# A change to a kernel

A Trainium2 kernel in raw Bass. Each change is traced through the code before it is run; then its result is given, and at the end why.

## The inputs

The reference program's inputs, by name, type and shape:

~~~text
x: float32 [8, 64, 1024]
ctx_2048: float32 [8, 1601, 1024]
mask_BxSx4224_bf0: bool [8, 64, 2112]
L0_xattn_wq: float32 [1024, 1024]
L0_xattn_wk: float32 [1024, 1024]
L0_xattn_wv: float32 [1024, 1024]
L0_xattn_wo: float32 [1024, 1024]
L0_attn_w_qkv: float32 [3072, 1024]
L0_attn_w_out: float32 [1024, 1024]
L0_ffn_Wg: float32 [8, 1024, 1024]
L0_ffn_Wu: float32 [8, 1024, 1024]
L0_ffn_Wd: float32 [8, 1024, 1024]
L0_ffn_Wr: float32 [1024, 8]
L0_ffn_temperature: float32 [1]
~~~

## The kernel

This version passes the check below. Parts that the changes do not touch are left out, as marked.

~~~python
import concourse.bass as bass
from concourse import mybir
from contextlib import ExitStack
F32 = mybir.dt.float32
F32R = mybir.dt.float32r
BF16 = mybir.dt.bfloat16
I32 = mybir.dt.int32
ALU = mybir.AluOpType
ACT = mybir.ActivationFunctionType
AX = mybir.AxisListType
P = 128
B, QL, D, KV = 8, 64, 1024, 1601
C = D // P
# ... lines 14 to 17 left out
HALF = 512
UNIT = 2048
RING = 4
AHEAD = RING - 1
MORE_RAW = 2
KFULL = 3 * HALF
KREM = KV - KFULL
KTAIL = KREM + 1
# ... lines 26 to 28 left out
FULL, KEY_LAST, VALUE_LAST, BLOCK = "full", "key_last", "value_last", "block"
def attention_units():
    blocks = iter(range(C))
    def stretch(what, b, extra):
        for u in range(7):
            yield what, b, u
            if u == (4 if what == "keys" else 2) and extra:
                yield "block", None, next(blocks)
    units = list(stretch("keys", 0, True))
    for s in range(B):
        if s + 1 < B:
            units += stretch("keys", s + 1, s < 6)
        units += stretch("values", s, s == 0)
    assert next(blocks, None) is None
    return units
ATTENTION = attention_units()
U_Q, U_K = 0, 4
U_KEYS0 = 8
U_WO = U_KEYS0 + len(ATTENTION)
LATE = 6
HALVES = {("keys", 7, 3): 0, ("keys", 7, 5): 1, ("values", 6, 0): 2, ("values", 6, 2): 3, ("values", 6, 6): 4,
          ("values", 7, 1): 5}
U_QKV = U_WO + 4
# ... lines 52 to 55 left out
W_FFN = U_FFN - U_WO + W_WO
# ... lines 57 to 77 left out
def released():
    silent, table = 0, []
    def unit(sem, value):
        nonlocal silent
        if sem is None:
# ... lines 83 to 95 left out
    for what, b, u in ATTENTION:
        if what == "block":
            unit("block_ready", u + 1)
        elif what == "keys":
# ... lines 100 to 113 left out
def landing_slots():
    slots, counts, before, used, last = [], [], [], {}, {}
    for k in range(U_FFN + NE * PER_EXPERT):
        if U_KEYS0 <= k < U_WO:
            slot = (k - U_KEYS0) % (RING + MORE_RAW)
        else:
            slot = k % RING
        before.append(last.get(slot, -1))
        last[slot] = k
# ... lines 123 to 126 left out
class Steps:
    def __init__(self, engine, sem):
        self.engine, self.sem, self.n, self.k, self.i, self.per = engine, sem, 0, 0, 0, 0
# ... lines 130 to 132 left out
    def wait(self):
        self.engine.wait_ge(self.sem, self.n + self.k + self.per * self.i)
    def loop(self, i, per):
        self.n, self.k, self.i, self.per = self.n + self.k, 0, i, per
    def end(self, turns):
        assert self.k == self.per, (self.k, self.per)
        self.n, self.k, self.i, self.per = self.n + self.per * turns, 0, 0, 0
def perceiver_block(nc, x_d, ctx_d, keys_d, tail_d, w_d, wr_d, temp_d, ident_d, rope_d, route_d, count_d, out_d):
    with ExitStack() as ctx:
        def sb(name, shape, dt=F32):
            return ctx.enter_context(nc.sbuf_tensor(name, shape, dt))
        def sem(name):
            return ctx.enter_context(nc.semaphore(name))
        new_k_d = nc.dram_tensor("new_keys_t", (B, P, C * QL), F32).ap()
        x_mid_d = nc.dram_tensor("x_mid", (P, TT * D), F32).ap()
        x_norm_d = nc.dram_tensor("x_norm", (TOK, D), F32).ap()
        ps = ctx.enter_context(nc.psum_tensor("ps", [P, 8, HALF], F32))
        raw = sb("raw", [P, RING, UNIT])
        hi = sb("hi", [P, RING, UNIT], F32R)
        lo = sb("lo", [P, RING, UNIT], F32R)
        xq = sb("xq", [P, (B + 1) * C * QL])
        act_hi = sb("act_hi", [P, C, TOK], F32R)
        act_lo = sb("act_lo", [P, C, TOK], F32R)
        ident = sb("ident", [P, P])
        ident = ident[:, :]
        wr_hi = sb("wr_hi", [P, C, NE], F32R)
        wr_lo = sb("wr_lo", [P, C, NE], F32R)
        eps = sb("eps", [P, 1])
        stats = sb("stats", [P, TT, 2, 6])
        mv = sb("mv", [P, TT, 2])
        std = sb("std", [P, TT])
        rstd = sb("rstd", [P, TT])
        small = sb("small", [P, 15, TT * NE])
        item_w = sb("item_w", [P, TT, ITEMS])
        item_slot = sb("item_slot", [P, TT, ITEMS])
        meta = sb("meta", [P, 1 + MORE], I32)
        x = xq[:, 0:TT * D].rearrange("p (t d) -> p t d", t=TT)
        q = xq[:, :].rearrange("p (b c n) -> p b c n", b=B + 1, c=C)
        x_loaded = [sem(f"x_loaded{t}") for t in range(TT)]
        x_reloaded = sem("x_reloaded")
        x_mid_stored = sem("x_mid_stored")
        x_mid_loaded = [sem(f"x_mid_loaded{t}") for t in range(TT)]
        ident_loaded = sem("ident_loaded")
        router_loaded = sem("router_loaded")
        temp_loaded = sem("temp_loaded")
        landed = [sem(f"landed{s}") for s in range(RING + MORE_RAW)]
        new_landed = sem("new_landed")
        block_ready = sem("block_ready")
        block_copied = sem("block_copied")
        block_turned = sem("block_turned")
        new_v_copied = sem("new_v_copied")
        scaled_ready = sem("scaled_ready")
        new_p_ready = sem("new_p_ready")
        new_p_copied = sem("new_p_copied")
        early_copied = sem("early_copied")
        late_p_cleared = sem("late_p_cleared")
        late_ready = sem("late_ready")
        late_hi = sem("late_hi")
# ... lines 191 to 196 stand in the diff
        dve_step = sem("dve_step")
        eps_set = sem("eps_set")
        stats_ready = sem("stats_ready")
        std_ready = sem("std_ready")
        xn_ready = sem("xn_ready")
        ln_hi = sem("ln_hi")
        ln_turned = sem("ln_turned")
        ln_lo = sem("ln_lo")
        v_copied = sem("v_copied")
        kv_stored = [sem(f"kv_stored{s}") for s in range(2)]
        q_hi_done = sem("q_hi_done")
        q_split = sem("q_split")
        s_ready = sem("s_ready")
        lorow_ready = sem("lorow_ready")
        s_evac = sem("s_evac")
        negmax_ready = sem("negmax_ready")
        p_ready = sem("p_ready")
        pt_ready = sem("pt_ready")
        pt_hi_done = sem("pt_hi_done")
        pt_split = sem("pt_split")
        o_ready = sem("o_ready")
        rinv_ready = sem("rinv_ready")
        twice_built = sem("twice_built")
        o_norm = sem("o_norm")
        ot_ready = sem("ot_ready")
        ot_hi_done = sem("ot_hi_done")
        ot_split = sem("ot_split")
        tq_ready = sem("tq_ready")
        tq_evac = sem("tq_evac")
        hs_ready = sem("hs_ready")
        hs_used = sem("hs_used")
        hs_shifted = sem("hs_shifted")
        hs_exp = sem("hs_exp")
        hp_ready = sem("hp_ready")
        hpt_ready = sem("hpt_ready")
        hpt_evac = sem("hpt_evac")
        ho_ready = sem("ho_ready")
        ho_hi = sem("ho_hi")
        ho_split = sem("ho_split")
        wr_hi_done = sem("wr_hi_done")
        wr_split = sem("wr_split")
        logits_ready = sem("logits_ready")
# ... lines 239 to 273 left out
        with ExitStack() as phase:
# ... lines 275 to 279 left out
            new_v = pb("new_v", [P, TT, D])
# ... lines 281 to 294 left out
        with ExitStack() as phase:
            qk = pb("qk", [P, TT, 2 * D])
            sc = pb("head_scores", [P, 2, D])
# ... lines 298 to 305 left out
        with ExitStack() as phase:
            with ExitStack() as early:
                def eb(name, shape, dt=F32):
                    return early.enter_context(nc.sbuf_tensor(name, shape, dt))
                rows = eb("rows", [P, NT, D])
                y = eb("y", [P, NT, D])
                sel = eb("sel", [P, TT, CAP], BF16)
                token_w = eb("token_w", [P, TT, ITEMS, LIST], BF16)
                item_list = eb("item_list", [P, TT, LIST], BF16)
                listed = eb("listed", [P, NT, LIST])
                slot_token = eb("slot_token", [P, NT])
                slot_w = eb("slot_w", [P, NT])
                source = eb("source", [P, NT], I32)
                target = eb("target", [P, 2, NT], I32)
                target_w = eb("target_w", [P, NT])
                count_b = eb("count_b", [P, 3, P], BF16)
                member_b = eb("member_b", [P, TT * NE], BF16)
            pb("qk_space", [P, TT, 2 * D])
            h_hi = pb("h_hi", [P, C, H_COLS], F32R)
            h_lo = pb("h_lo", [P, C, H_COLS], F32R)
            pb("front_end", [P, 4 * D - 2 * C * H_COLS])
            count_c = pb("count_c", [P, 2 * P])
            earlier, ones = count_c[:, 0:P], count_c[:, P:2 * P]
            earlier_b, later_b, ones_b = (count_b[:, j, :] for j in range(3))
            route_c = pb("route_c", [P, ROUTE])
            places = route_c[:, 0:CAP]
            expert_ids = route_c[:, CAP:CAP + NE]
            earlier_expert = route_c[:, CAP + NE:CAP + NE + NE * NE]
            token_id, token_p, token_t = (route_c[:, CAP + NE + NE * NE + j * TT:CAP + NE + NE * NE + (j + 1) * TT]
                                          for j in range(3))
        gate_up = xq[:, 0:4 * CAP].rearrange("p (s j n) -> p s j n", s=2, j=2)
        spare = xq[:, TT * D:TT * D + 2 * TT * NE * NE].rearrange("p (s n) -> p s n", s=2)
        logits_t = xq[0:NE, TT * D:TT * D + TOK]
        xg = act_hi
        def xn_rows(n, t):
            if n == 2 and t >= 2:
                return qkt[:, :, :].rearrange("p (s c) n -> p s (c n)", s=2)[:, t - 2, :]
            return xn1[:, t, :] if n == 0 else xn2[:, t % 2, :]
        v = x
        free = released()
        release = {"gu_ready": gu_ready, "y_ready": y_ready, "out_ready": out_ready, "unit_used": unit_used,
                   "s_ready": s_ready, "o_ready": o_ready, "block_ready": block_ready}
        assert len(free) == U_FFN + NE * PER_EXPERT
        slots, counts, before = landing_slots()
        def raw_of(k):
            slot = slots[k] if k < len(slots) else k % RING
            return raw[:, slot, :] if slot < RING else raw_more[:, slot - RING, :]
        def landing(k):
            if k < len(slots):
# ... lines 355 to 366 stand in the diff
                if u < 6:
                    load(k, keys_d[b, u])
                    return
                whole = raw_of(k)[:, 0:C * (KTAIL + QL)]
                load(k, tail_d[b].rearrange("p c n -> p (c n)"), dst=whole[:, 0:C * KTAIL])
                if b == 0:
                    for j in range(2):
                        sp.wait_ge(kv_stored[j], 16 * 4)
                sp.dma_start(whole[:, C * KTAIL:], new_k_d[b]).then_inc(new_landed, 16)
            def load_values(k, b, u):
                if u < 6:
                    load(k, ctx_d[b, 2 * P * u:2 * P * (u + 1), :].rearrange("(p j) d -> p j d", j=2),
                         dst=raw_of(k).rearrange("p (j d) -> p j d", j=2))
                else:
                    load(k, ctx_d[b, KFULL:KV, :], dst=raw_of(k)[0:KREM, 0:D])
            def load_block(k, f):
                load(k, w_d[W_V + f // 2, :, (f % 2) * D:(f % 2 + 1) * D], dst=raw_of(k)[:, 0:D])
            for t in range(TT):
                sp.dma_start(x[:, t, :], x_d[t * P:(t + 1) * P, :]).then_inc(x_loaded[t], 16)
                if t == 0:
                    sp.dma_start(ident, ident_d).then_inc(ident_loaded, 16)
                if t == 1:
                    load(0, w_d[0])
            for k in range(1, RING):
                load(k, w_d[k])
            sp.dma_start(wr_raw[:, :, :], wr_d).then_inc(router_loaded, 16)
            sp.dma_start(temp, temp_d).then_inc(temp_loaded, 16)
            for k in range(RING, U_KEYS0):
                load(k, w_d[k])
            for n, (what, b, u) in enumerate(ATTENTION):
                if what == "keys":
                    load_keys(U_KEYS0 + n, b, u)
                elif what == "values":
                    load_values(U_KEYS0 + n, b, u)
                else:
                    load_block(U_KEYS0 + n, u)
            for k in range(RING):
                load(U_WO + k, w_d[W_WO + k])
            with sp.Fori(0, (U_FFN + NE * PER_EXPERT - U_WO) // RING - 1) as i:
                for k in range(RING):
                    load(U_WO + RING + k, w_d[4 * i + (W_WO + RING + k)], RING, i)
            sp.wait_ge(meta_ready, 1)
            more = sp.value_load(meta[0:1, 0:1], min_val=0, max_val=MORE)
            with sp.If(more > 0):
                with sp.Fori(0, more) as j:
                    e = sp.value_load(meta[0:1, bass.ds(j + 1, 1)], min_val=0, max_val=NE - 1)
                    for k in range(PER_EXPERT):
                        load(U_FFN + NE * PER_EXPERT + k, w_d[PER_EXPERT * e + (W_FFN + k)], PER_EXPERT, j)
            sp.wait_ge(scattered, 64 * NE + 16)
        @block.gpsimd
        def _(pool):
            for f in range(C):
# ... lines 419 to 424 stand in the diff
            pool.wait_ge(ot_split, B - LATE)
            pool.dma_start(rope_c[:, :], rope_d).then_inc(rope_loaded, 16)
            pool.wait_ge(xn_ready, 2 * TT)
            pool.dma_start(x_mid_d, xq[:, 0:TT * D]).then_inc(x_mid_stored, 16)
            pool.wait_ge(x_mid_stored, 16)
            for t in range(TT):
                pool.wait_ge(ho_ready, t + 1)
                pool.dma_start(x[:, t, :], x_mid_d[:, t * D:(t + 1) * D]).then_inc(x_mid_loaded[t], 16)
            pool.wait_ge(ho_split, TT)
            pool.dma_start(route_c[:, :], route_d).then_inc(route_loaded, 16)
            pool.dma_start(count_c[:, :], count_d).then_inc(count_loaded, 16)
            for t in range(TT):
                pool.wait_ge(xn_ready, 2 * TT + t + 1)
                pool.dma_start(x_norm_d[t * P:(t + 1) * P, :], xn_rows(2, t)).then_inc(x_norm_stored, 16)
            pool.dma_start(out_d.rearrange("(t p) d -> p t d", p=P), x[:, :, :]).then_inc(scattered, 16)
            def gather(e):
                pool.wait_ge(list_ready, e + 1)
                pool.sem_inc(pool_passed, 1)
                pool.wait_ge(x_norm_stored, 16 * TT)
                for n in range(NT):
                    pool.indirect_dma_start(rows[0:R, n, :], None, x_norm_d,
                                            bass.IndirectOffsetOnAxis(ap=source[0:R, n:n + 1], axis=0))\
                        .then_inc(gathered[n], 16)
            def scatter(e, parts=((0, 0), (0, 1), (1, 0), (1, 1))):
                for g, n in parts:
                    pool.wait_ge(y_done, 4 * e + (2 * g + n + 2))
                    pool.sem_inc(pool_passed, 1)
                    pool.wait_ge(scattered, 16)
                    pool.indirect_dma_start(out_d.rearrange("t (g d) -> (t g) d", g=2),
                                            bass.IndirectOffsetOnAxis(ap=target[0:R, g, n:n + 1], axis=0),
                                            y[0:R, n, g * HALF:(g + 1) * HALF], None, compute_op=ALU.add)\
                        .then_inc(scattered, 16)
            gather(0)
            for e in range(NE):
                if e + 1 < NE:
                    gather(e + 1)
                    scatter(e)
            scatter(NE - 1, ((0, 0), (0, 1), (1, 0)))
            pool.wait_ge(meta_ready, 1)
            more = pool.value_load(meta[0:1, 0:1], min_val=0, max_val=MORE)
            scatter(NE - 1, ((1, 1),))
            with pool.If(more > 0):
                with pool.Fori(0, more) as j:
                    gather(j + NE)
                    scatter(j + NE)
                    pool.wait_ge(scattered, 64 * j + (64 * (NE + 1) + 16))
        TURN_BANK = 2
        LIST_BANK = 5
        SUM_AT = (NCH - 8) * QL + 8
        FIRST_BANK = 7
        Y_BANK = (0, 2)
        GU_BANK = (0, 6)
        LN_BANK = 4
        LOGITS_BANK = 3
        LOGITS_T_BANK = 2
        TQ_BANK, S_BANK, HO_BANK = 2, 6, 4
        P_BANK = (6, 6, 2, 6)
        TAIL_AT = (NCH - 1 - 8) * QL
        BLOCK_BANK, LATE_BANK, NEW_V_BANK, NEW_P_BANK = 3, 3, 4, 5
        def scores_at(j, rows):
# ... lines 485 to 517 stand in the diff
                kind = kind_of(k)
                at, value = landing(k)
                act.wait_ge(at, 16 * (per // RING) * i + value)
                if kind == KEY_LAST:
                    act.wait_ge(new_landed, 16 * (ATTENTION[k - U_KEYS0][1] + 1))
                if used:
                    act.wait_ge(*used)
                elif k >= RING:
                    name, value = free[k - RING + per]
                    grows = free[k - RING + 2 * per][1] - value
                    act.wait_ge(release[name], grows * i + (value - grows) if per else value)
                if kind == KEY_LAST:
                    (hi_a, hi_b), (raw_a, raw_b) = tail_parts(hi, k), tail_parts(raw, k)
                    act.activation(hi_a, raw_a, ACT.Copy)
                    act.activation(hi_b, raw_b, ACT.Copy).then_inc(hi_done, 1)
                    return
                act.activation(part(hi, k, kind), part(raw, k, kind), ACT.Copy).then_inc(hi_done, 1)
            def deviation(n, t):
                act.wait_ge(stats_ready, TT * n + t + 1)
                act.activation(std[:, t:t + 1], mv[:, t, 1:2], ACT.Sqrt, bias=eps[:, 0:1]).then_inc(std_ready, 1)
            def transposed_hi(n, t):
                for h in range(2):
                    j = 2 * t + h
                    act.wait_ge(ln_turned, 2 * TT * n + j + 1)
                    act.activation(act_hi[:, 4 * h:4 * h + 4, t * P:(t + 1) * P],
                                   ps[:, LN_BANK + j % 4, :].rearrange("p (c n) -> p c n", c=4),
                                   ACT.Copy).then_inc(ln_hi, 1)
            def logits_copy(t):
                act.wait_ge(logits_summed, t + 1)
                act.activation(logits_t[:, t * P:(t + 1) * P], ps[0:NE, LOGITS_T_BANK, t * P:(t + 1) * P],
                               ACT.Copy).then_inc(logits_out, 1)
            def norm(n):
                for t in range(TT):
                    if t > 0:
                        transposed_hi(n, t - 1)
                    deviation(n, t)
                if n == 2:
                    logits_copy(0)
                    act.activation(small[:, 14, 29:30], eps[:, :], ACT.Exp).then_inc(y_done, 1)
                    logits_copy(1)
                transposed_hi(n, TT - 1)
            act.wait_ge(eps_set, 1)
# ... lines 560 to 576 left out
            def score_rows(s, j):
                at = j * HALF if j < 3 else KFULL - 1
                w = HALF if j < 3 else KTAIL + QL
# ... lines 580 to 620 left out
            def late(h):
                act.wait_ge(late_ready, h + 1)
                act.activation(half_tile(act_hi, h), ps[:, LATE_BANK, :].rearrange("p (c n) -> p c n", c=4),
# ... lines 624 to 633 left out
            def attention():
                copied = 0
                for n, (what, b, u) in enumerate(ATTENTION):
                    split(U_KEYS0 + n + AHEAD)
                    if n > 0 and ATTENTION[n - 1][0] == "block":
                        block_copy(ATTENTION[n - 1][2])
                    if what == "keys":
# ... lines 641 to 643 left out
                        if u == 0 and copied < blocks_before(n):
# ... lines 645 to 657 left out
                    elif what == "values":
# ... lines 659 to 664 left out
                        if u == 2 and copied < blocks_before(n):
# ... lines 666 to 673 left out
                    before_this = HALVES.get(ATTENTION[n - 1])
                    if before_this is not None:
                        late(before_this)
                assert copied == C
            for k in range(U_Q, U_KEYS0):
                split(k + AHEAD)
                if k == U_KEYS0 - 3:
# ... lines 681 to 684 left out
            split(U_WO + 3)
# ... lines 686 to 761 left out
                    act.wait_ge(rows_turned, 4 * e + (b + 1))
                    act.activation(xg[:, 2 * b:2 * b + 2, 0:CAP],
                                   ps[:, TURN_BANK + b, 0:2 * CAP].rearrange("p (c n) -> p c n", c=2),
                                   ACT.Copy).then_inc(xg_hi, 1)
            def item(e, u0, first, more):
                if first:
                    for k in range(AHEAD):
                        split(u0 + k, PER_EXPERT, e)
                    turned_hi(e)
                for k in range(PER_EXPERT):
                    if more or k + AHEAD < PER_EXPERT:
                        split(u0 + k + AHEAD, PER_EXPERT, e, used=(gu_ready, 8 * e + 1) if k == 0 else None)
                    if k < 8:
                        bank = GU_BANK[k % 2]
                        act.wait_ge(gu_ready, 8 * e + (k + 1))
                        if k >= 2:
                            act.wait_ge(h_split, 8 * e + (k - 1))
                        act.activation(gate_up[:, k % 2, :, :], ps[:, bank:bank + 2, CAP:2 * CAP],
                                       ACT.Copy).then_inc(gu_copied, 1)
                        act.wait_ge(gu_added, 8 * e + (k + 1))
                        act.activation(gate_up[:, k % 2, 0, :], gate_up[:, k % 2, 0, :], ACT.Silu).then_inc(silu_done, 1)
                    if k == 7 and more:
                        turned_hi(e + 1)
                    if k in (9, 11):
                        g = (k - 9) // 2
                        act.wait_ge(target_ready, e + 1)
                        for n in range(NT):
                            act.wait_ge(y_ready, 4 * e + (2 * g + n + 1))
                            act.activation(y[0:R, n, g * HALF:(g + 1) * HALF], ps[0:R, Y_BANK[g] + n, :], ACT.Copy,
                                           scale=target_w[0:R, n:n + 1]).then_inc(y_done, 1)
            turned_hi(0)
            act.wait_ge(scattered, 16)
            with act.Fori(0, NE - 1) as e:
                item(e, U_FFN, False, True)
            item(NE - 1, U_FFN, False, False)
            act.wait_ge(meta_ready, 1)
            more = act.value_load(meta[0:1, 0:1], min_val=0, max_val=MORE)
            with act.If(more > 0):
                with act.Fori(0, more) as j:
                    item(j + NE, U_FFN, True, False)
        @block.vector
        def _(dve):
# ... lines 804 to 815 stand in the diff
                steps.done(dve.bn_stats(stats[:, t, h, :], x[:, t, h * HALF:(h + 1) * HALF]))
            def moments(t, first=0):
                for h in range(first, 2):
                    half_stats(t, h)
                steps.wait()
                dve.bn_aggr(mv[:, t, :], stats[:, t, :, :].rearrange("p h n -> p (h n)")).then_inc(stats_ready, 1)
            def normalise(n, t):
                dve.wait_ge(std_ready, TT * n + t + 1)
                steps.done(dve.reciprocal(rstd[:, t:t + 1], std[:, t:t + 1]))
                steps.wait()
                if t >= 2 and n == 1:
                    dve.wait_ge(ln_turned, 2 * TT * n + 2 * (t - 2) + 2)
                dve.tensor_scalar(xn_rows(n, t), x[:, t, :], mv[:, t, 0:1], rstd[:, t:t + 1],
                                  ALU.subtract, ALU.mult).then_inc(xn_ready, 1)
            def transposed_lo(n, t):
                for h in range(2):
                    j = 2 * t + h
                    to = (slice(None), slice(4 * h, 4 * h + 4), slice(t * P, (t + 1) * P))
                    dve.wait_ge(ln_hi, 2 * TT * n + j + 1)
                    dve.tensor_tensor(act_lo[to], ps[:, LN_BANK + j % 4, :].rearrange("p (c n) -> p c n", c=4),
                                      act_hi[to], ALU.subtract).then_inc(ln_lo, 1)
            dve.memset(eps[:, :], EPS).then_inc(eps_set, 1)
            for t in range(2):
                dve.wait_ge(x_loaded[t], 16)
                moments(t)
            normalise(0, 0)
            normalise(0, 1)
            split(0)
            transposed_lo(0, 0)
            transposed_lo(0, 1)
            for t in range(2, TT):
                dve.wait_ge(x_loaded[t], 16)
                moments(t)
            normalise(0, 2)
            normalise(0, 3)
            split(1)
            transposed_lo(0, 2)
            transposed_lo(0, 3)
            split(2)
            dve.wait_ge(wr_hi_done, 1)
            dve.tensor_tensor(wr_lo[:, :, :], wr_raw[:, :, :], wr_hi[:, :, :], ALU.subtract).then_inc(wr_split, 1)
            def q_lo(s):
                dve.wait_ge(q_hi_done, s + 1)
                dve.tensor_tensor(qs[:, s % 2, :, QL:P], q[:, s, :, :], qs[:, s % 2, :, 0:QL],
                                  ALU.subtract).then_inc(q_split, 1)
            def score_add(s, j):
                rows = rows_of_step(s)
                w = HALF if j < 3 else KTAIL + QL
# ... lines 864 to 874 left out
            def weights_lo(s):
                for h, (a, e) in enumerate(((0, 8), (8, NCH - 1))):
                    dve.wait_ge(pt_hi_done, 2 * s + h + 1)
                    dve.tensor_tensor(pt[:, a:e, QL:P], ps[:, 4 + h, 0:(e - a) * QL].rearrange("p (k n) -> p k n", n=QL),
                                      pt[:, a:e, 0:QL], ALU.subtract).then_inc(pt_split, 1)
# ... lines 880 to 884 left out
            def turned_lo(s):
# ... lines 886 to 888 left out
                dve.tensor_tensor(act_lo[to], ps[:, 6, :].rearrange("p (c n) -> p c n", c=C), act_hi[to],
                                  ALU.subtract).then_inc(ot_split, 1)
            def late(h):
                dve.wait_ge(late_hi, h + 1)
                dve.tensor_tensor(half_tile(act_lo, h), ps[:, LATE_BANK, :].rearrange("p (c n) -> p c n", c=4),
                                  half_tile(act_hi, h), ALU.subtract).then_inc(late_split, 1)
            def attention():
                for n, (what, b, u) in enumerate(ATTENTION):
                    split(U_KEYS0 + n + AHEAD)
                    if what == "keys":
# ... lines 899 to 907 left out
                    elif what == "values":
# ... lines 909 to 916 left out
                    before_this = HALVES.get(ATTENTION[n - 1])
                    if before_this is not None:
# ... lines 919 to 925 left out
            for k in range(U_Q, U_KEYS0):
# ... lines 927 to 937 left out
                if k == U_KEYS0 - 2:
# ... lines 939 to 941 left out
            split(U_WO + 3)
# ... lines 943 to 969 left out
            def rope(g, t, i):
# ... lines 971 to 983 left out
                dve.tensor_tensor(qk[:, t, bass.ds(i * D + g * HALF, HALF)], a, b, ALU.add).then_inc(evacuated, 1)
# ... lines 985 to 992 left out
            def heads_scores(t):
# ... lines 994 to 1001 left out
                dve.tensor_tensor(s3, s3, hmx.unsqueeze(2).to_broadcast([P, H, DH]),
                                  ALU.subtract).then_inc(hs_shifted, 1)
# ... lines 1004 to 1012 left out
            def heads_out(t):
                dve.wait_ge(ho_hi, t + 1)
                to = [a[:, :, t * P:(t + 1) * P].rearrange("p c (b n) -> p b c n", b=2) for a in (act_lo, act_hi)]
                dve.tensor_tensor(to[0], ps[:, HO_BANK:HO_BANK + 2, :].rearrange("p b (c n) -> p b c n", c=C), to[1],
                                  ALU.subtract).then_inc(ho_split, 1)
# ... lines 1018 to 1058 left out
            dve.tensor_tensor(later_b, ones, earlier, ALU.subtract)
# ... lines 1060 to 1070 left out
            dve.scalar_tensor_tensor(out=sm(4), in0=sm(3), scalar=CENTER, in1=sm(8),
                                     op0=ALU.subtract, op1=ALU.max).then_inc(dist_ready, 1)
# ... lines 1073 to 1094 left out
            dep(dve.tensor_tensor(sm3(2), rank3, sm3(1), ALU.subtract))
# ... lines 1096 to 1118 left out
            def three_parts(items, rest):
                w = item_w[:, :, items]
                dep(dve.tensor_copy(token_w[:, :, items, 2], w))
                dep(dve.tensor_tensor(rest, w, token_w[:, :, items, 2], ALU.subtract))
                dep(dve.tensor_copy(token_w[:, :, items, 3], rest))
                dep(dve.tensor_tensor(token_w[:, :, items, 4], rest, token_w[:, :, items, 3], ALU.subtract))
# ... lines 1125 to 1138 left out
            def overflow():
# ... lines 1140 to 1150 left out
                for a in range(2):
                    steps.done(dve.tensor_scalar(over[:, a, :, :], item_slot[:, :, 0:NE], float(CAP * (a + 1)), None,
                                                 ALU.subtract))
# ... lines 1154 to 1188 left out
            def turned_lo(e):
                for b in range(4):
                    dve.wait_ge(xg_hi, 4 * e + (b + 1))
                    dve.tensor_tensor(xg[:, 2 * b:2 * b + 2, CAP:2 * CAP],
                                      ps[:, TURN_BANK + b, 0:2 * CAP].rearrange("p (c n) -> p c n", c=2),
                                      xg[:, 2 * b:2 * b + 2, 0:CAP], ALU.subtract).then_inc(xg_done, 1)
            def item(e, u0, first, more):
                if first:
                    for k in range(AHEAD):
                        split(u0 + k, PER_EXPERT, e)
                    build_list(e, bass.ds(e, 1))
                    take_list(e)
                    turned_lo(e)
                take_target(e)
                for k in range(PER_EXPERT):
                    if more or k + AHEAD < PER_EXPERT:
                        split(u0 + k + AHEAD, PER_EXPERT, e)
                    if k < 8:
                        bank, both = GU_BANK[k % 2], gate_up[:, k % 2, :, :]
                        gate, up = both[:, 0, :], both[:, 1, :]
                        dve.wait_ge(gu_copied, 8 * e + (k + 1))
                        dve.tensor_tensor(both, ps[:, bank:bank + 2, 0:CAP], both, ALU.add).then_inc(gu_added, 1)
                        dve.wait_ge(silu_done, 8 * e + (k + 1))
                        steps.done(dve.tensor_tensor(gate, up, gate, ALU.mult))
                        steps.wait()
                        steps.done(dve.tensor_copy(h_hi[:, k, 0:CAP], gate))
                        steps.wait()
                        dve.tensor_tensor(h_lo[:, k, 0:CAP], gate, h_hi[:, k, 0:CAP],
                                          ALU.subtract).then_inc(h_split, 1)
                    if k == 1 and more:
                        build_list(e + 1, bass.ds(e + 1, 1))
                    if k == 3 and more:
                        take_list(e + 1)
                    if k == 7 and more:
                        turned_lo(e + 1)
                    if k == 8 and not more and not first:
                        overflow()
            turned_lo(0)
            with dve.Fori(0, NE - 1) as e:
                steps.loop(e, 22)
                item(e, U_FFN, False, True)
                steps.end(NE - 1)
            item(NE - 1, U_FFN, False, False)
            more = dve.value_load(meta[0:1, 0:1], min_val=0, max_val=MORE)
            with dve.If(more > 0):
                with dve.Fori(0, more) as j:
                    steps.loop(j, 22)
                    item(j + NE, U_FFN, True, False)
                    steps.end(0)
# ... lines 1238 to 1243 stand in the diff
                pe.matmul(out, a_hi, b_lo, start=False, stop=False)
                return pe.matmul(out, a_lo, b_hi, start=False, stop=last)
            def norm(n, t):
                if n == 0 and t == 0:
                    pe.wait_ge(ident_loaded, 16)
                pe.wait_ge(xn_ready, TT * n + t + 1)
                for h in range(2):
                    j = 2 * t + h
                    if j >= 4:
                        pe.wait_ge(ln_lo, 2 * TT * n + j - 3)
                    for c in range(4):
                        ins = pe.transpose(ps[:, LN_BANK + j % 4, c * P:(c + 1) * P],
                                           xn_rows(n, t)[:, (4 * h + c) * P:(4 * h + c + 1) * P], ident)
                    ins.then_inc(ln_turned, 1)
            def stationary_unit(k, out, wait, per=0, i=0):
                unit_ready(k, per, i)
                for j in range(2):
                    wait(j)
                    for c in range(C):
                        at = slice(j * D + c * P, j * D + (c + 1) * P)
                        ins = three(ps[:, out(j), :], hi[:, k % RING, at], lo[:, k % RING, at],
                                    act_hi[:, c, :], act_lo[:, c, :], c == 0, c == C - 1)
                    yield ins
            def projection(u0, base, first_bank=4, per=0, i=0, out_per=0, before=lambda half, t: None):
                for g in range(2):
                    bank = (first_bank + 4 * g) % 8
                    for half in range(2):
                        k = u0 + 2 * g + half
                        ins = None
                        unit_ready(k, per, i)
                        for t in range(TT):
                            if g == 0:
                                before(half, t)
                            if half == 0:
                                pe.wait_ge(evacuated, base + 4 * g + t - 7 + out_per * i)
                            for c in range(4):
                                cc = 4 * half + c
                                rows = slice(t * P, (t + 1) * P)
                                cols = slice(c * HALF, (c + 1) * HALF)
                                ins = three(ps[:, bank + t, :], act_hi[:, cc, rows], act_lo[:, cc, rows],
                                            hi[:, k % RING, cols], lo[:, k % RING, cols], cc == 0, cc == C - 1)
                            if half == 1:
# ... lines 1286 to 1288 left out
            def chunk(u0, out, g, t, bank):
                for half in range(2):
                    k = u0 + 2 * g + half
                    unit_ready(k)
                    for c in range(4):
# ... lines 1294 to 1296 left out
                        ins = three(ps[:, bank, :], act_hi[:, cc, rows], act_lo[:, cc, rows],
                                    hi[:, k % RING, cols], lo[:, k % RING, cols], cc == 0, cc == C - 1)
                ins.then_inc(out_ready, 1)
            def half_tokens(j, h):
                cols = slice(h * TOK // 2, (h + 1) * TOK // 2)
                for c in range(C):
                    at = slice(j * D + c * P, j * D + (c + 1) * P)
                    ins = three(ps[:, j, cols], hi[:, 0, at], lo[:, 0, at], act_hi[:, c, cols], act_lo[:, c, cols],
# ... lines 1305 to 1317 left out
            for k in range(1, U_KEYS0):
# ... lines 1319 to 1323 left out
            def score_block(s, u, k):
# ... lines 1325 to 1337 left out
                w = HALF if u < 6 else KTAIL + QL
                for c in range(n):
                    cc = 4 * (u % 2) + c
                    for b, buf in enumerate((hi, lo)):
                        ins = pe.matmul(scores_at(j, slice(0, P)), qs[:, s % 2, cc, :], buf[:, k % RING, c * w:(c + 1) * w],
# ... lines 1343 to 1352 left out
            def turn_weights(s):
                pe.wait_ge(p_ready, s + 1)
                for kc in range(NCH - 1):
                    n = P if kc < 12 else KREM
# ... lines 1357 to 1399 left out
            def value_block(f, k):
# ... lines 1401 to 1405 left out
                for c in range(C):
                    at = slice(c * P, (c + 1) * P)
                    ins = three(ps[:, BLOCK_BANK, :], hi[:, k % RING, at], lo[:, k % RING, at],
# ... lines 1409 to 1419 left out
            def values(s, u, k):
# ... lines 1421 to 1431 left out
                for j in range(2 if u < 6 else 1):
                    kc = 2 * u + j
                    rows = slice(0, P if kc < 12 else KREM)
                    for h in range(2):
                        at = slice(j * D + h * HALF, j * D + (h + 1) * HALF)
                        for b, buf in enumerate((hi, lo)):
                            ins = pe.matmul(ps[:, 6 + h, :], pt[rows, kc, :], buf[rows, k % RING, at],
# ... lines 1439 to 1443 left out
            def attention():
                turned_blocks = 0
                for n, (what, b, u) in enumerate(ATTENTION):
                    k = U_KEYS0 + n
                    if what == "block":
                        value_block(u, k)
                    elif what == "keys":
# ... lines 1451 to 1461 left out
                    else:
# ... lines 1463 to 1466 left out
                        if u in (1, 6) and turned_blocks < blocks_before(n):
# ... lines 1468 to 1472 left out
                    if (what, b, u) in HALVES:
                        late(HALVES[what, b, u])
# ... lines 1475 to 1478 left out
            for t in range(TT):
# ... lines 1480 to 1483 left out
                chunk(U_WO, O_WO, 0, t, t)
            for t in range(TT):
                pe.wait_ge(evacuated, O_WO + t + 1)
                chunk(U_WO, O_WO, 1, t, t)
# ... lines 1488 to 1495 left out
            def heads_t(t):
# ... lines 1497 to 1502 left out
                for w in range(2):
                    for c in range(C):
                        ins = pe.transpose(ps[:, TQ_BANK + 2 * w + c // 4, (c % 4) * P:(c % 4 + 1) * P],
                                           qk[:, t, w * D + c * P:w * D + (c + 1) * P], ident)
# ... lines 1507 to 1658 left out
            def item(e, u0, first, more):
# ... lines 1660 to 1664 left out
                for f in range(8):
# ... lines 1666 to 1672 left out
                    for j in range(2):
                        for c in range(C):
                            if f == 0 and j == 0 and c % 2 == 0:
                                pe.wait_ge(xg_done, 4 * e + (c // 2 + 1))
                            at = slice(j * D + c * P, j * D + (c + 1) * P)
                            out = ps[:, GU_BANK[f % 2] + j, 0:2 * CAP]
                            if c == C - 1:
                                pe.matmul(out[:, 0:CAP], lo[:, k % RING, at], xg[:, c, 0:CAP], start=False, stop=False)
                            ins = pe.matmul(out, hi[:, k % RING, at], xg[:, c, 0:2 * CAP], start=c == 0, stop=c == C - 1)
                            if c < C - 1:
                                pe.matmul(out[:, 0:CAP], lo[:, k % RING, at], xg[:, c, 0:CAP], start=False, stop=False)
# ... lines 1684 to 1689 left out
                for g in range(2):
                    for half in range(2):
# ... lines 1692 to 1699 left out
                        for n in range(NT):
                            for c in range(4):
# ... lines 1702 to 1704 left out
                                ins = three(ps[:, Y_BANK[g] + n, :], h_hi[:, cc, rows_of], h_lo[:, cc, rows_of],
                                            hi[:, k % RING, cols], lo[:, k % RING, cols], cc == 0, cc == C - 1)
# ... lines 1707 to 1725 left out
def kernel(**inputs):
# ... lines 1727 to 1730 left out
    def stationary(w):
        return w.reshape(C, P, -1, P).transpose(2, 1, 0, 3).reshape(-1, P, D)
# ... lines 1733 to 1737 left out
    qkv = g["L0_attn_w_qkv"].reshape(4, 3, D // 4, D)
# ... lines 1739 to 1741 left out
    units += [moving(qkv[:, n].reshape(D, D).T) for n in (0, 2, 1)]
# ... lines 1743 to 1748 left out
    in_pairs = context[:, :KFULL].reshape(B, 6, P, 2, D).transpose(0, 1, 3, 2, 4).reshape(B, KFULL, D)
    keys = in_pairs.reshape(B, 3, HALF, 2, 4, P).transpose(0, 1, 3, 5, 4, 2).reshape(B, 6, P, UNIT)
    tail = context[:, KFULL - 1:].reshape(B, KTAIL, C, P).transpose(0, 3, 2, 1)
# ... lines 1752 to 1769 left out
    arrays = {
        "x_in": g["x"].reshape(TOK, D),
        "context": context,
        "keys": keys,
# ... lines 1774 to 1784 left out
    args = [nc.dram_tensor(k, v.shape, F32, kind="ExternalInput").ap() for k, v in arrays.items()]
    out = nc.dram_tensor("out", (TOK, D), F32, kind="ExternalOutput").ap()
    perceiver_block(nc, *args, out)
    r = _run(nc, [arrays], core_ids=[0])
    return r.results[0]["out"].reshape(B, QL, D)
~~~

## The check

Each version is built for the chip and then run in the instruction-level simulator with its race detector on. The run must end, and the outputs must be finite and agree with the reference within bounds. A version can fail by a data race, a semaphore race, a deadlock, NaN or inf, wrong values, a read of memory that it has not written, or a refusal by the build. The simulator fills memory that was never written with NaN and refuses most reads of bytes that still belong to an earlier tile.

## Change 1, to the kernel above

~~~diff
--- before.py
+++ after.py
@@ -191,6 +191,7 @@
         late_split = sem("late_split")
         hi_done = sem("hi_done")
         lo_done = sem("lo_done")
+        tail_lo = sem("tail_lo")
         unit_used = sem("unit_used")
         out_ready = sem("out_ready")
         evacuated = sem("evacuated")
@@ -355,12 +356,43 @@
                 return landed[slots[k]], 16 * counts[k]
             u = k - PER_EXPERT
             return landed[slots[u]], 16 * (counts[u] + PER_EXPERT // RING)
+        def part(buf, k, kind):
+            whole = raw_of(k) if buf is raw else buf[:, k % RING, :]
+            if kind == KEY_LAST:
+                return whole[:, 0:C * (KTAIL + QL)]
+            if kind == VALUE_LAST:
+                return whole[0:KREM, 0:D]
+            if kind == BLOCK:
+                return whole[:, 0:D]
+            return whole
+        def half_tile(buf, h):
+            return buf[:, 4 * (h % 2):4 * (h % 2) + 4, (h // 2) * P:(h // 2 + 1) * P]
+        def blocks_before(n):
+            return sum(what == "block" for what, _, _ in ATTENTION[:n])
+        def tail_parts(buf, k):
+            whole = part(buf, k, KEY_LAST)
+            if buf is raw:
+                return (whole[:, 0:C * KTAIL].rearrange("p (c n) -> p c n", c=C),
+                        whole[:, C * KTAIL:].rearrange("p (c n) -> p c n", c=C))
+            by_chunk = whole.rearrange("p (c n) -> p c n", c=C)
+            return by_chunk[:, :, 0:KTAIL], by_chunk[:, :, KTAIL:]
+        def tails_before(k):
+            return sum(kind_of(m) in (KEY_LAST, VALUE_LAST) for m in range(U_KEYS0, k))
+        def kind_of(k):
+            if not U_KEYS0 <= k < U_WO:
+                return FULL
+            what, b, u = ATTENTION[k - U_KEYS0]
+            if what == "block":
+                return BLOCK
+            return FULL if u < 6 else (KEY_LAST if what == "keys" else VALUE_LAST)
         block = ctx.enter_context(nc.Block())
         @block.sync
         def _(sp):
             def load(k, src, per=0, i=0, dst=None):
                 last = before[k] if k < len(slots) else k - RING
                 if last >= 0:
+                    if not per and kind_of(last) in (KEY_LAST, VALUE_LAST):
+                        sp.wait_ge(tail_lo, tails_before(last + 1))
                     sp.wait_ge(lo_done, last + 1 + per * i)
                 sp.dma_start(raw_of(k) if dst is None else dst, src).then_inc(landing(k)[0], 16)
             def load_keys(k, b, u):
@@ -419,6 +451,19 @@
                 pool.wait_ge(evacuated, O_QK + C + f + 1)
                 pool.dma_start(new_k_d[:, :, f * QL:(f + 1) * QL].rearrange("b p n -> p b n"),
                                kvs[:, f % 2, :].rearrange("p (b n) -> p b n", b=B)).then_inc(kv_stored[f % 2], 16)
+            for n in range(len(ATTENTION)):
+                k = U_KEYS0 + n
+                kind = kind_of(k)
+                if kind not in (KEY_LAST, VALUE_LAST):
+                    continue
+                pool.wait_ge(hi_done, k + 1)
+                if kind == KEY_LAST:
+                    (lo_a, lo_b), (raw_a, raw_b), (hi_a, hi_b) = (tail_parts(a, k) for a in (lo, raw, hi))
+                    pool.tensor_tensor(lo_a, raw_a, hi_a, ALU.subtract)
+                    pool.tensor_tensor(lo_b, raw_b, hi_b, ALU.subtract).then_inc(tail_lo, 1)
+                else:
+                    pool.tensor_tensor(part(lo, k, kind), part(raw, k, kind), part(hi, k, kind),
+                                       ALU.subtract).then_inc(tail_lo, 1)
             pool.wait_ge(q_split, B)
             pool.wait_ge(o_ready, B)
             pool.dma_start(x[:, :, :], x_d.rearrange("(t p) d -> p t d", p=P)).then_inc(x_reloaded, 16)
@@ -485,33 +530,6 @@
             return ps[rows, j, 0:HALF] if j < 3 else ps[rows, 5, TAIL_AT:TAIL_AT + KTAIL + QL]
         def rows_of_step(s):
             return slice(QL * (s % 2), QL * (s % 2 + 1))
-        def part(buf, k, kind):
-            whole = raw_of(k) if buf is raw else buf[:, k % RING, :]
-            if kind == KEY_LAST:
-                return whole[:, 0:C * (KTAIL + QL)]
-            if kind == VALUE_LAST:
-                return whole[0:KREM, 0:D]
-            if kind == BLOCK:
-                return whole[:, 0:D]
-            return whole
-        def half_tile(buf, h):
-            return buf[:, 4 * (h % 2):4 * (h % 2) + 4, (h // 2) * P:(h // 2 + 1) * P]
-        def blocks_before(n):
-            return sum(what == "block" for what, _, _ in ATTENTION[:n])
-        def tail_parts(buf, k):
-            whole = part(buf, k, KEY_LAST)
-            if buf is raw:
-                return (whole[:, 0:C * KTAIL].rearrange("p (c n) -> p c n", c=C),
-                        whole[:, C * KTAIL:].rearrange("p (c n) -> p c n", c=C))
-            by_chunk = whole.rearrange("p (c n) -> p c n", c=C)
-            return by_chunk[:, :, 0:KTAIL], by_chunk[:, :, KTAIL:]
-        def kind_of(k):
-            if not U_KEYS0 <= k < U_WO:
-                return FULL
-            what, b, u = ATTENTION[k - U_KEYS0]
-            if what == "block":
-                return BLOCK
-            return FULL if u < 6 else (KEY_LAST if what == "keys" else VALUE_LAST)
         @block.scalar
         def _(act):
             def split(k, per=0, i=0, used=None):
@@ -804,12 +822,10 @@
             steps = Steps(dve, dve_step)
             def split(k, per=0, i=0):
                 kind = kind_of(k)
+                if kind in (KEY_LAST, VALUE_LAST):
+                    dve.sem_inc(lo_done, 1)
+                    return
                 dve.wait_ge(hi_done, k + 1 + per * i)
-                if kind == KEY_LAST:
-                    (lo_a, lo_b), (raw_a, raw_b), (hi_a, hi_b) = (tail_parts(a, k) for a in (lo, raw, hi))
-                    dve.tensor_tensor(lo_a, raw_a, hi_a, ALU.subtract)
-                    dve.tensor_tensor(lo_b, raw_b, hi_b, ALU.subtract).then_inc(lo_done, 1)
-                    return
                 dve.tensor_tensor(part(lo, k, kind), part(raw, k, kind), part(hi, k, kind),
                                   ALU.subtract).then_inc(lo_done, 1)
             def half_stats(t, h):
@@ -1238,6 +1254,8 @@
         @block.tensor
         def _(pe):
             def unit_ready(k, per=0, i=0):
+                if kind_of(k) in (KEY_LAST, VALUE_LAST):
+                    pe.wait_ge(tail_lo, tails_before(k + 1))
                 pe.wait_ge(lo_done, k + 1 + per * i)
             def three(out, a_hi, a_lo, b_hi, b_lo, first, last):
                 pe.matmul(out, a_hi, b_hi, start=first, stop=False)
~~~

### Trace

1. The diff, hunk by hunk.
   - Semaphores: adds `tail_lo`.
   - Before the Block: `part`, `half_tile`, `blocks_before`, `tail_parts` and `kind_of` move up unchanged; `tails_before(k)` is new.
   - SP `load`: adds a wait on `tail_lo` when the slot's last user was a tail unit.
   - Pool: a new loop over tail units computes `lo = raw - hi` and increments `tail_lo`.
   - The old helper definitions are deleted.
   - DVE `split`: a tail unit now gets only `dve.sem_inc(lo_done, 1)`, with no wait on `hi_done` and no subtraction.
   - PE `unit_ready`: adds a wait on `tail_lo` for tails, ahead of the `lo_done` wait.

2. The unit numbers by hand. `stretch("keys", 0, True)` gives u0 to u4, a block, u5, u6, so n=0..7 and k=8..15; the first tail is k=15. Keys 1 takes n=8..15, with its tail at k=23. Values 0 with its block takes n=16..23, with its tail at k=31. The total is 56+7 for keys and blocks plus 56+1, or 120, so `U_WO` is 128. The last tail is n=119, k=127. There are 16 tails, and `tails_before(16)` is 1, `tails_before(24)` is 2, `tails_before(128)` is 16.

3. Do the moved names resolve? `tails_before` calls `kind_of`, defined after it, but the call happens only inside the engine functions. `raw_of`, `raw`, `hi`, `lo` and `ATTENTION` exist above. Nothing else between the old and new position rebinds these names in the printed lines. This closes.

4. Is the Pool arithmetic legal and ordered? All operands are SBUF, so the PSUM ban on GpSimd does not apply. The shapes are those DVE used: [128, 8, 66] and [128, 8, 64] for the keys tail (KREM=65, KTAIL=66), and [65, 1024] for the values tail. The F32R output is written by a plain elementwise subtract, as DVE did; the Trainium skill does not say that Pool differs there. The second key instruction carries the increment. Each Q7 core works in order and completion needs all eight, so when the second completes the first is done, and neither reads what the other wrote.

5. May Pool overwrite `lo[k % 4]` while PE still reads unit k-4? Pool waits `hi_done >= k+1`. ACT increments that only after `act.wait_ge(release[name], ...)` or the `used` wait, which cover PE's release of unit k-4. For k=15 this frees k=11 in place 3. Pool is therefore ordered after PE's reads through ACT.

6. Can raw be reloaded too soon under Pool? Tail k=15 sits in slot 7 % 6 = 1; the next user is n=13, k=21. SP has `last=15`, kind KEY_LAST, so it waits `tail_lo >= 1`. At the end, `U_WO+0..3` follow n=114..117 in slots 0..3, none of them a tail. The loads with `per` have predecessors from `U_WO` upward, which are FULL. Tail 127 lies in slot 5, and PE waits `tail_lo >= 16` for it. This holds.

7. Could Pool's order deadlock? Pool first stores the eight `kvs` parts, then meets the tail loop. Tail 15 needs `new_landed`, which needs `kv_stored`, which Pool finished issuing before the loop. Of the later waits `q_split >= B` and `o_ready >= B`, the second comes after all the value units are consumed, and tail 127 must be split before the last `o_ready`. No cycle appears in the printed lines.

8. Next, `lo_done`. Formerly every increment was attached to the DVE subtraction that wrote the unit, so value m meant units 0..m-1 had been written. Now `dve.sem_inc(lo_done, 1)` stands alone. The PSUM page of the Trainium skill states that a sequencer-only instruction waits for earlier engine instructions to be dispatched, not to complete, and that a trailing increment is not a completion signal. Does anything hold this increment until the previous subtraction has ended?

9. The first case. At n=3 DVE runs `split(14)`: `dve.wait_ge(hi_done, 15)`, then the subtraction into `lo[:, 2, :]`, 2048 elements per partition, with `lo_done` to become 15 on completion. At n=4 it runs `split(15)`, which is only `sem_inc`. With units 0..13 complete, `lo_done` is 14. If the increment fires while unit 14's subtraction is in flight, `lo_done` becomes 15 without `lo` of unit 14 having been written.

10. Who takes that 15? PE's `unit_ready(14)` is not a tail, so it has only `pe.wait_ge(lo_done, 15)`. Either the subtraction's increment or the bare one can meet it. PE then reads `lo[:, 2, ...]` through `score_block` while DVE writes it. SP's reload of unit 14's slot 0 also waits `lo_done >= 15` and could overwrite raw under DVE's read.

11. Does work between the two splits close it? The removed branch lost `dve.wait_ge(hi_done, k + 1)`, but that wait follows ACT, not DVE's own subtraction. The DVE body of the keys branch at u=3 is left out; a self-wait there could drain DVE, and no printed line shows one. `score_add`, if run there, would work on an earlier chunk, and a wait on PE for that chunk would not depend on unit 14. No printed `Steps.wait` lies between the two splits.

12. A middle and the last trip. For values 0, the units are u0,u1,u2,block,u3..u6 at n=16..23; unit 30's subtraction is issued at n=19 and the bare increment for 31 at n=20. For values 7, unit 126 is issued at n=115 and the bare increment for 127 at n=116. The ambiguity recurs at both of these tails. The wait for a tail itself is sound because of `tail_lo`; it is the unit before a tail, and any older one still queued, that loses its guarantee.

13. Would in-order queues rescue this? DVE is strict FIFO for engine instructions, yet a bare increment is a sequencer action. The existing `pool.sem_inc(pool_passed, 1)` follows a wait and announces that the wait was passed, a purpose which needs no completion of an earlier compute write; it does not establish safety here.

14. Weighing. Names, shapes, slots, Pool's writes and the `tail_lo` protocol close. The open fault is `lo_done`, fed by completion increments and by an unordered sequencer increment: `pe.wait_ge(lo_done, 15)` for unit 14 can be met by either. The semaphore ambiguity comes first, with a data race on `lo` as its consequence. The forecast is a semaphore race; a pass remains possible if the bare increment is treated as ordered behind DVE's earlier work or an unprinted self-wait intervenes.

Verdict before the run: it fails with a semaphore race (chance of passing: 27 in 100).

### Result

The version failed with a semaphore race.

~~~text
SemaphoreRace: DVE (I-2398) increments semaphore 133:lo_done from 15 to 16 and is not ordered after SP (I-93)'s wait for it >= 13, which can be met by DVE (I-2389) (incremented it to 13) and also by this update: on hardware the wait may pass after either.
~~~

## Trying a fix

Steps 8 to 10 and 12 found this: I-2398 is unit 15's bare `dve.sem_inc(lo_done, 1)`, and SP's wait for 13 guards slot 4 of unit 12, whose subtraction is I-2389. The repair must order each bare increment behind all k earlier ones.

~~~diff
--- before.py
+++ after.py
@@ -824,4 +824,5 @@
                 kind = kind_of(k)
                 if kind in (KEY_LAST, VALUE_LAST):
+                    dve.wait_ge(lo_done, k)
                     dve.sem_inc(lo_done, 1)
                     return
~~~

Units 0 to k-1 each give one increment, so `dve.wait_ge(lo_done, k)` waits for exactly those before the bare one. Every wait for at most k is then safe, and a tail's own completion stays with `tail_lo`. DVE waits only for its own earlier work, so no cycle arises. The remaining risk is a second fault, hidden because the run stopped at the first tail: in Pool's arithmetic or in an ordering that DVE's dropped `hi_done` wait gave. A pass is likely. Chance of passing: 85 in 100.

The patched version passed the check.

The run confirms that waiting for the k earlier increments orders each bare one, and that Pool's subtractions and the `tail_lo` waits pass once this fault is gone; the patched version was not run on a chip. The patch cures the fault. At each of the 16 tails DVE issues nothing more until the subtractions of the earlier units have completed. The "must" of the try is too strict: a bare increment ordered after each wait that does not count it would be safe as well.

## Why change 1 failed

The PSUM page of the Trainium skill gives the rule: a sequencer increment waits for earlier engine instructions to be dispatched, not to complete. In the passing kernel each increment hung on its own subtraction, so `lo_done` rose in completion order. Keeping the removed `hi_done` wait would not have cured this: by the printed lines it follows ACT's copies and, through PE's release of unit k-4, the subtractions up to that unit, but not those of the three units before the tail. On a chip `raw` could be overwritten, or an unwritten `lo` read early.

The trace in hindsight. Steps 8, 9 and 12 decided it: a bare increment counts among completion increments. The message names another pair than steps 9 and 10 put first, unit 12's subtraction and SP's wait rather than unit 14's and PE's, yet step 12's "any older one still queued" covers it, and step 10 names an SP reload. Step 11 rested on left-out DVE lines; the first result settles that nothing there ordered the increment for the checker. Pool's subtraction and the `tail_lo` waits, steps 4 to 7, are kept in the patched version, which passes.

To carry over. When work moves off an engine and a bare `sem_inc` stays behind to keep a count in step, check whether that increment can fire before the same engine's earlier completion increments on that semaphore. Take as exposed every wait that does not count it, unless the increment is ordered after that wait or after the increments that the wait counts.
